# A change to a kernel

A Trainium2 kernel in Tile for eight cores. Each change is traced through the code before it is run; then its result is given, and at the end why.

## The inputs

From the reference program:

~~~python
kernel_name = 'mk_adaln_d1_jaxref_r8_6dfbe1'
~~~

The reference program's inputs, by name, type and shape, before any split over the cores:

~~~text
L0_attn_x: bfloat16 [4, 512, 128]
L0_attn_Wqkv: bfloat16 [384, 128]
L0_attn_bqkv: bfloat16 [384]
L0_attn_gq: bfloat16 [128]
L0_attn_gk: bfloat16 [128]
L0_attn_Wout: bfloat16 [128, 128]
L0_attn_bout: bfloat16 [128]
L0_attn_gout: bfloat16 [128]
L0_ffn_w_router: bfloat16 [8, 128]
L0_ffn_w_gate: bfloat16 [8, 256, 128]
L0_ffn_w_up: bfloat16 [8, 256, 128]
L0_ffn_w_down: bfloat16 [8, 128, 256]
L0_ffn_ln_gamma: bfloat16 [128]
L0_ffn_ln_beta: bfloat16 [128]
L0_c: bfloat16 [4, 128]
L0_wmod: bfloat16 [128, 768]
~~~

## The kernel

This version passes the check below. Lines that stand in the diff are not repeated here, as marked.

~~~python
import numpy as np
import concourse.bass as bass
from concourse import mybir
from concourse.libnrt import (
    PhysicalAddress,
    get_dma_mask_from_physical,
    logical_to_physical_core_id,
)
from concourse.masks import make_identity
F32 = mybir.dt.float32
BF16 = mybir.dt.bfloat16
ACT = mybir.ActivationFunctionType
ALU = mybir.AluOpType
P = 128
GROUPS = [list(range(8))]
NW = (4, 2, 2, 3, 4)
def input_shard_spec():
    return {
        "L0_attn_x": (("core_a", "core_b"), None, None),
        "L0_c": (("core_a", "core_b"), None),
    }
def _const_pack():
    eye = np.eye(P, dtype=np.float32)
    swap = np.roll(eye, 64, axis=1)
    kd_head = (np.arange(P) % 64) // 4
    vd_head = np.arange(P) // 8
    mask = (kd_head[:, None] == vd_head[None, :]).astype(np.float32)
    mask16 = (kd_head[:, None] == np.arange(16)[None, :]).astype(np.float32)
    return np.concatenate([eye, swap, 0.5 * eye, mask, mask16], axis=1)
def _rope():
    inv = 1.0 / (10000.0 ** (np.arange(0, 8, 2, dtype=np.float32) / 8.0))
    f = np.outer(np.arange(512, dtype=np.float32), inv).astype(np.float32)
# ... lines 33 to 47 stand in the diff
    def as_row(ap):
        return ap.rearrange("(o d) -> o d", o=1)
    def as_col(ap):
        return ap.rearrange("(p o) -> p o", o=1)
    with (
        tc.sbuf_pool(name="sb", bufs=1) as sb,
        tc.sbuf_pool(name="wk", bufs=3) as wk,
# ... lines 55 to 62 stand in the diff
            psml = p1.tile([P, 512], F32, tag="sml", name="psml")
            pdm = p1.tile([P, 512], F32, tag="dm", name="pdm")
            used = [0]
            def small(w, name):
                used[0] += w
                return psml[:, used[0] - w : used[0]]
            xs = t_([P, 4, P], BF16, "xs")
            ccol = t_([P, 1], BF16, "ccol")
            wmod = t_([P, 768], BF16, "wmod")
            wq = t_([P, 3, P], BF16, "wq")
            ident = t_([P, P], BF16, "ident")
            cp = t_([P, 528], BF16, "cp")
            eyeswap, ihalf = cp[:, 0:256], cp[:, 256:384]
            mask, mask16 = cp[:, 384:512], cp[:, 512:528]
            bv = t_([1, P], BF16, "bv")
            cols = t_([P, 4], BF16, "cols")
            gob = t_([P, 2], BF16, "gob")
            bo = t_([1, P], BF16, "bo")
            gbt = t_([P, 2, P], BF16, "gbt")
            wo = t_([P, 2, P], BF16, "wo")
            wr = t_([8, P], BF16, "wr")
            ropek = t_([P, 2, 2, 256], BF16, "ropek")
            ropeq = t_([P, 2, 256], BF16, "ropeq")
            x_o = t_([P, 2, P], BF16, "x_o")
            wgT = t_([P, 1, 2048], BF16, "wgT")
            wuT = t_([P, 1, 2048], BF16, "wuT")
            wdT = t_([P, 2, 1024], BF16, "wdT")
            epsc = t_([P, 5], F32, "epsc")
            V.memset(epsc[:, 0:1], 1e-5)
            zt = t_([P, 512], BF16, "zt")
            V.memset(zt[:], 0.0)
            V.memset(epsc[:, 1:2], 1.1920929e-07)
            V.memset(epsc[:, 2:3], 1.1920929e-07 * 1e-12)
            V.memset(epsc[:, 3:4], float(np.exp(-1.0)))
# ... lines 97 to 135 stand in the diff
            def rsqrt(out, in_, scale, eps):
                n = in_.shape[-1]
                sd = wk.tile([P, 4], F32, name="sd")
                S.activation(sd[:, 0:n], in_, ACT.Sqrt, scale=scale, bias=eps)
                return lambda: V.reciprocal(out, sd[:, 0:n])
            keep_warm(4)
            halfp = T.partition_id() % 2
            keep_warm(NW[0])
            sw = t_([P, 2], F32, "sw")
            sc32 = t_([P, 1], F32, "sc32")
            sc2 = t_([P, 2], BF16, "sc2")
# ... lines 147 to 159 stand in the diff
            xn = t_([P, 4, P], BF16, "xn")
            hT = t_([P, 4, P], BF16, "hT")
            def norm(i):
                V.tensor_scalar(xn[:, i, :], xs[:, i, :], mv[:, i, 0:1], rs[:, i : i + 1], op0=ALU.subtract, op1=ALU.mult)
            for i in (0, 1):
                V.bn_stats(st[:, i, :], xs[:, i, :])
# ... lines 166 to 246 stand in the diff
            sqq = t_([P, 256], BF16, "sqq")
            prod = t_([P, 2, 2, 256], BF16, "prod")
# ... lines 249 to 285 stand in the diff
                G.tensor_scalar(w[1][:, 0:n], ab, 0.5, None, op0=ALU.max)
                G.tensor_tensor(out, w[0][:, 0:n], w[1][:, 0:n], op=ALU.mult)
            gac = t_([P, 3], F32, "gac")
            gates(gac[:, 0:1], ga_, gaa[:], 1)
            G.tensor_tensor(gac[:, 1:2], gac[:, 0:1], gob[:, 0:1], op=ALU.mult)
            G.tensor_tensor(gac[:, 2:3], gac[:, 1:2], gob[:, 1:2], op=ALU.mult)
            gbc = t_([P, 1], BF16, "gbc")
            G.tensor_copy(gbc[:], gac[:, 2:3])
# ... lines 294 to 301 stand in the diff
            pkv = A([P, 129], F32, "pkv")
            for i in range(4):
                T.matmul(pkv[:], lhsT=kf[:, i, :], rhs=v1[:, i, :], start=(i == 0), stop=(i == 3))
            kvm = t_([P, 144], BF16, "kvm")
# ... lines 306 to 343 stand in the diff
            V.reciprocal(rden[:], den[:])
            at = t_([P, 2, P], BF16, "at")
            atT = t_([P, 256], BF16, "atT")
            paT = [A([P, P], BF16, f"paT{i}") for i in range(2)]
            po = [A([P, 256], F32, f"po{i}") for i in range(2)]
            for i in range(2):
                V.tensor_tensor(at[:, i, :].rearrange("p (h e) -> p h e", h=16), pden[:, i, 0:128].rearrange("p (h e) -> p h e", h=16), rden[:, i, :].unsqueeze(2).to_broadcast([P, 16, 8]), op=ALU.mult)
# ... lines 351 to 357 stand in the diff
            V.tensor_copy(atT[:, 128:256], paT[1][:])
            so = t_([P, 2], F32, "so")
            junk = t_([P, P], BF16, "junk")
            rro = t_([P, 2], F32, "rro")
            x2 = t_([P, 2, P], F32, "x2")
            st2 = t_([P, 2, 6], F32, "st2")
            mv2 = t_([P, 2, 2], F32, "mv2")
            rs2 = t_([P, 2], F32, "rs2")
            xh = t_([P, 2, P], BF16, "xh")
            h2T = t_([P, 2, P], BF16, "h2T")
            x2b = t_([P, 2, P], F32, "x2b")
            lg = t_([P, 2, 8], F32, "lg")
            mx = t_([P, 2, 8], F32, "mx")
            sm = t_([P, 2, 1], F32, "sm")
            z = t_([P, 2, 8], F32, "z")
            th = t_([P, 2, 8], F32, "th")
            ge = t_([P, 2, 8], F32, "ge")
            rw = t_([P, 2, 8], BF16, "rw")
            ro = []
            for i in range(2):
                T.matmul(po[i][:], lhsT=atT[:, i * 128 : i * 128 + 128], rhs=woT[:], start=False, stop=True)
            for i in range(2):
# ... lines 380 to 392 stand in the diff
            G.tensor_copy(woR[:, 0, :], rt[:, 1, :])
            G.tensor_tensor(woR[:, 1, :], rt[:, 1, :], woR[:, 0, :], op=ALU.subtract)
            ppr = small(16, "ppr")
            for i in range(2):
                for k in range(2):
                    T.matmul(ppr[:, 8 * i : 8 * i + 8], lhsT=atT[:, i * 128 : i * 128 + 128], rhs=woR[:, k, :], start=(k == 0), stop=(k == 1))
            gbr = t_([P, P], F32, "gbr")
            gates(gbr[:], gr[:], gm[:], P)
            gbg = t_([P, P], F32, "gbg")
# ... lines 402 to 456 stand in the diff
                    T.matmul(prw[:, k, :], lhsT=rw[:, i, 4 * s + k : 4 * s + k + 1].to_broadcast([P, P]), rhs=ihalf, start=True, stop=True)
            def scale(i, s, a, b):
                rwb = wk.tile([P, 4, P], BF16, name="rwb")
                S.activation(rwb[:, a:b, :], prws[i, s][:, a:b, :], ACT.Copy)
                for k in range(a, b, 2):
                    G.tensor_tensor(xsc[:, i, 4 * s + k : 4 * s + k + 2, :], h2T[:, i : i + 1, :].to_broadcast([P, 2, P]), rwb[:, k : k + 2, :], op=ALU.mult)
            def scale_v(i):
                V.tensor_tensor(xsc[:, i, 0:2, :], h2T[:, i : i + 1, :].to_broadcast([P, 2, P]), prws[i, 0][:, 0:2, :], op=ALU.mult)
            def up(u):
                i, q = u // 4, u % 4
                pu_ = A([P, 4, P], F32, "pu_")
                for j in range(4):
                    T.matmul(pu_[:, j, :], lhsT=wuT[:, 0, (4 * q + j) * 128 : (4 * q + j) * 128 + 128], rhs=xsc[:, i, 2 * q + j // 2, :], start=True, stop=True)
                hh = hhs[u] = wk.tile([P, 4, P], BF16, name="hh")
                V.tensor_tensor(hh[:].rearrange("p j c -> p (j c)"), sgs[u][:], pu_[:].rearrange("p j c -> p (j c)"), op=ALU.mult)
            def down(u):
                i, q = u // 4, u % 4
                if q == 0:
                    ys.append(p1.tile([P, P], F32, tag=["dm", "sml"][i], name=f"y{i}"))
                for j in range(4):
                    e, c = 2 * q + j // 2, j % 2
                    T.matmul(ys[i][:], lhsT=hhs[u][:, j, :], rhs=wdT[:, c, e * 128 : e * 128 + 128], start=(q == 0 and j == 0), stop=(q == 3 and j == 3))
# ... lines 479 to 531 stand in the diff
            V.bn_aggr(mvy[:, 1, :], sty[:, 1, :])
# ... lines 533 to 553 stand in the diff
~~~

## The check

Each version is built for the chip and then run in the instruction-level simulator with its race detector on. The run must end, and the outputs must be finite and agree with the reference within bounds. A version can fail by a data race, a semaphore race, a deadlock, NaN or inf, wrong values, a read of memory that it has not written, or a refusal by the build. The simulator fills memory that was never written with NaN and refuses most reads of bytes that still belong to an earlier tile. Tile gives a tile its slot at its first write; tiles of one tag take their slots in the order in which the code first writes them, while other ready work may be reordered; a deadlock over slots is found when the kernel is built.

## Change 1, to the kernel above

~~~diff
--- before.py
+++ after.py
@@ -33,15 +33,18 @@
     c, s = np.tile(np.cos(f), (1, 32)), np.tile(np.sin(f), (1, 32))
     s[:, 64:] *= -1.0
     t = np.stack([c, s])
-    t = t.reshape(2, 2, P, 2, P).transpose(1, 4, 0, 3, 2)
-    return np.ascontiguousarray(t.reshape(2 * P, 512))
+    k = t.reshape(2, 2, P, 2, P).transpose(1, 4, 0, 3, 2)
+    q = t.reshape(2, 2, 256, P).transpose(1, 3, 0, 2)
+    return np.ascontiguousarray(k.reshape(2 * P, 512)), np.ascontiguousarray(q.reshape(2 * P, 512))
 def kernel(tc, ins, outs):
     import ml_dtypes
     nc = tc.nc
     V, S, T, G, SP = nc.vector, nc.scalar, nc.tensor, nc.gpsimd, nc.sync
     bf = ml_dtypes.bfloat16
     cpack_d = nc.inline_tensor(_const_pack().astype(bf), name="cpack")
-    rope_d = nc.inline_tensor(_rope().astype(bf), name="rope")
+    rope_k, rope_q = _rope()
+    ropek_d = nc.inline_tensor(rope_k.astype(bf), name="rope_k")
+    ropeq_d = nc.inline_tensor(rope_q.astype(bf), name="rope_q")
     x_d, out_d = ins["L0_attn_x"], outs[0]
     wqkv_d = ins["L0_attn_Wqkv"]
     bqkv_d = ins["L0_attn_bqkv"]
@@ -55,8 +58,8 @@
     ):
         def t_(shape, dt, name):
             return sb.tile(shape, dt, name=name)
-        gath = t_([P, 8, 256], BF16, "gath")
-        mine = t_([P, 256], BF16, "mine")
+        gath = [nc.dram_tensor(f"gath{i}", [8, P, P], BF16) for i in range(2)]
+        mine = [t_([P, P], BF16, f"mine{i}") for i in range(2)]
         with tc.manual_schedule(), tc.psum_pool(name="ps", bufs=6) as ps, tc.psum_pool(name="p1", bufs=1) as p1:
             def A(shape, dt, name):
                 return ps.tile(shape, dt, tag="a", name=name)
@@ -97,39 +100,34 @@
             V.memset(epsc[:, 4:5], -0.5)
             eps_ln, eps_rms, eps_q = epsc[:, 0:1], epsc[:, 1:2], epsc[:, 2:3]
             x_v = x_d[0, :, :].rearrange("(h p t) d -> p h t d", h=2, p=P, t=2)
+            warm = t_([P, 3], F32, "warm")
+            S.activation(warm[:, 0:1], eps_ln, ACT.Sqrt)
             with nc.allow_non_contiguous_dma(reason="small vectors"):
-                for h in range(2):
-                    SP.dma_start(xs[:, 2 * h : 2 * h + 2, :], x_v[:, h, :, :])
-                S.dma_start(ccol[:], as_col(ins["L0_c"][0, :]))
-                G.dma_start(wmod[:], ins["L0_wmod"][:, :])
+                G.dma_start(wmod[:, 0:256], ins["L0_wmod"][:, 0:256])
+                SP.dma_start(xs[:, 0:2, :], x_v[:, 0, :, :])
+                SP.dma_start(ccol[:], as_col(ins["L0_c"][0, :]))
+                SP.dma_start(xs[:, 2:4, :], x_v[:, 1, :, :])
                 SP.dma_start(wq[:], wqkv_d[:, :].rearrange("(j c) d -> c j d", j=3))
-                S.dma_start(cols[:, 0:2], bqkv_d[0:256].rearrange("(j p) -> p j", j=2))
-                S.dma_start(cols[:, 2:3], as_col(ins["L0_attn_gq"][:]))
-                S.dma_start(cols[:, 3:4], as_col(ins["L0_attn_gk"][:]))
+                SP.dma_start(cols[:, 0:2], bqkv_d[0:256].rearrange("(j p) -> p j", j=2))
                 SP.dma_start(cp[:], cpack_d[:, :])
-                SP.dma_start(ropek[:].rearrange("p h s t -> p h (s t)"), rope_d[:, :].rearrange("(h p) n -> p h n", h=2))
+                SP.dma_start(ropek[:].rearrange("p h s t -> p h (s t)"), ropek_d[:, :].rearrange("(h p) n -> p h n", h=2))
                 SP.dma_start(bv[:], as_row(bqkv_d[256:384]))
                 half = SP.partition_id() % 2
-                SP.dma_start(ropeq[:], rope_d[bass.ds(half * 128, 128), :].rearrange("p (s c) -> p s c", s=2))
-                SP.dma_start(x_o[:], x_d[0, bass.ds(half * 256, 256), :].rearrange("(p t) d -> p t d", t=2))
+                SP.dma_start(ropeq[:], ropeq_d[bass.ds(half * 128, 128), :].rearrange("p (s c) -> p s c", s=2))
+                SP.dma_start(x_o[:], x_d[0, bass.ds(half * 256, 256), :].rearrange("(t p) d -> p t d", t=2))
                 SP.dma_start(wo[:, 0, :], ins["L0_attn_Wout"][:, :])
                 SP.dma_start_transpose(wgT[:], ins["L0_ffn_w_gate"][:, :, :].rearrange("e f d -> (e f) d"))
                 SP.dma_start_transpose(wuT[:], ins["L0_ffn_w_up"][:, :, :].rearrange("e f d -> (e f) d"))
                 SP.dma_start_transpose(wdT[:], ins["L0_ffn_w_down"][:, :, :].rearrange("e d f -> (e d) f"))
-            warm = t_([P, 3], F32, "warm")
-            S.activation(warm[:, 0:1], eps_ln, ACT.Sqrt)
             make_identity(nc, ident[:])
-            onesf = t_([P, P], F32, "onesf")
-            V.memset(onesf[:], 1.0)
-            meanf = t_([P, P], F32, "meanf")
-            V.memset(meanf[:], -1.0 / P)
+            onesb = t_([P, P], BF16, "onesb")
+            V.memset(onesb[:], 1.0)
             ones_row = t_([1, P], BF16, "ones_row")
             V.memset(ones_row[:], 1.0)
             ones_col = t_([P, 1], BF16, "ones_col")
             V.memset(ones_col[:], 1.0)
             v1 = t_([P, 4, 129], BF16, "v1")
             V.memset(v1[:, :, 128:129], 1.0)
-            V.memset(gath[:], 0.0)
             def keep_warm(n, w=512):
                 for _ in range(n):
                     T.matmul(pdm[:, 0:w], lhsT=zt[:, 0:128], rhs=zt[:, 0:w], start=True, stop=True)
@@ -147,13 +145,14 @@
             st = t_([P, 4, 6], F32, "st")
             mv = t_([P, 4, 2], F32, "mv")
             rs = t_([P, 4], F32, "rs")
-            cf = t_([P, 1], F32, "cf")
             with nc.allow_non_contiguous_dma(reason="small vectors"):
+                G.dma_start(cols[:, 2:3], as_col(ins["L0_attn_gq"][:]))
+                G.dma_start(cols[:, 3:4], as_col(ins["L0_attn_gk"][:]))
+                G.tensor_tensor(sw[:, 0:1], epsc[:, 3:4], ccol[:], op=ALU.pow)
+                G.dma_start(wmod[:, 256:768], ins["L0_wmod"][:, 256:768])
+                G.dma_start(wr[:], ins["L0_ffn_w_router"][:, :])
                 G.dma_start(gob[:, 0:1], as_col(ins["L0_attn_gout"][:]))
-                G.tensor_copy(cf[:], ccol[:])
-                G.tensor_tensor(sw[:, 0:1], epsc[:, 3:4], cf[:], op=ALU.pow)
                 G.dma_start(gob[:, 1:2], as_col(ins["L0_attn_bout"][:]))
-                G.dma_start(wr[:], ins["L0_ffn_w_router"][:, :])
                 G.dma_start(bo[:], as_row(ins["L0_attn_bout"][:]))
                 for i, n in enumerate(["L0_ffn_ln_gamma", "L0_ffn_ln_beta"]):
                     G.dma_start(gbt[:, i, :], as_row(ins[n][:]).to_broadcast([P, P]))
@@ -166,81 +165,73 @@
             for i in (0, 1):
                 V.bn_aggr(mv[:, i, :], st[:, i, :])
             r01 = rsqrt(rs[:, 0:2], mv[:, 0:2, 1], 1.0, eps_ln)
-            for i in (2, 3):
-                V.bn_stats(st[:, i, :], xs[:, i, :])
+            V.bn_stats(st[:, 2, :], xs[:, 2, :])
+            V.tensor_scalar(sw[:, 1:2], sw[:, 0:1], 1.0, None, op0=ALU.add)
+            V.bn_stats(st[:, 3, :], xs[:, 3, :])
+            V.reciprocal(sw[:, 1:2], sw[:, 1:2])
             r01()
-            for i in (2, 3):
-                V.bn_aggr(mv[:, i, :], st[:, i, :])
+            V.bn_aggr(mv[:, 2, :], st[:, 2, :])
+            V.tensor_tensor(sc32[:], ccol[:], sw[:, 1:2], op=ALU.mult)
+            V.bn_aggr(mv[:, 3, :], st[:, 3, :])
             r23 = rsqrt(rs[:, 2:4], mv[:, 2:4, 1], 1.0, eps_ln)
+            V.tensor_copy(sc2[:, 0:1], sc32[:])
             norm(0)
-            V.tensor_scalar(sw[:, 1:2], sw[:, 0:1], 1.0, None, op0=ALU.add)
+            V.tensor_tensor(sc2[:, 1:2], sc32[:], sc2[:, 0:1], op=ALU.subtract)
             norm(1)
-            V.reciprocal(sw[:, 1:2], sw[:, 1:2])
             r23()
-            V.tensor_tensor(sc32[:], cf[:], sw[:, 1:2], op=ALU.mult)
             norm(2)
-            V.tensor_copy(sc2[:, 0:1], sc32[:])
             norm(3)
-            V.tensor_tensor(sc2[:, 1:2], sc32[:], sc2[:, 0:1], op=ALU.subtract)
             wT = t_([P, 384], BF16, "wT")
             pw = A([P, 384], F32, "pw")
+            ptr = [A([P, 2, P], BF16, f"ptr{h}") for h in range(2)]
+            def modcol(dst, blk, one=False):
+                for k in range(2):
+                    T.matmul(dst, lhsT=wmod[:, blk * 128 : blk * 128 + 128], rhs=sc2[:, k : k + 1], start=(k == 0), stop=(k == 1 and not one))
+                if one:
+                    T.matmul(dst, lhsT=ones_row[:], rhs=ones_row[0:1, 0:1], start=False, stop=True)
+            def flip(i):
+                T.transpose(ptr[i // 2][:, i % 2, :], xn[:, i, :], ident[:])
             ev, od = ident[:, bass.ds(0, 64, step=2)], ident[:, bass.ds(1, 64, step=2)]
             for j in range(2):
                 for b, m in enumerate([ev, od]):
                     T.matmul(pw[:, j * 128 + b * 64 : j * 128 + b * 64 + 64], lhsT=wq[:, j, :], rhs=m, start=True, stop=True)
             T.matmul(pw[:, 256:384], lhsT=wq[:, 2, :], rhs=ident[:], start=True, stop=True)
-            ptr = [A([P, 2, P], BF16, f"ptr{h}") for h in range(2)]
+            pm = small(5, "pm")
+            modcol(pm[:, 0:1], 0)
+            modcol(pm[:, 1:2], 1, True)
+            for i in range(4):
+                flip(i)
+            mcol = t_([P, 5], F32, "mcol")
+            S.activation(wT[:], pw[:], ACT.Copy)
+            S.activation(mcol[:, 0:2], pm[:, 0:2], ACT.Copy)
+            sa, ca1, sb_, cb1, ga_ = (mcol[:, i : i + 1] for i in range(5))
             pc = small(4, "pc")
             T.matmul(pc[0:64, 0:4], lhsT=ev, rhs=cols[:], start=True, stop=True)
             T.matmul(pc[64:128, 0:4], lhsT=od, rhs=cols[:], start=True, stop=True)
-            pwr = small(8, "pwr")
-            T.matmul(pwr[:, 0:8], lhsT=wr[:], rhs=ident[0:8, 0:8], start=True, stop=True)
-            S.activation(wT[:], pw[:], ACT.Copy)
+            S.activation(hT[:, 0:2, :], ptr[0][:], ACT.Identity, bias=sa, scale=ca1)
+            V.tensor_scalar(hT[:, 2:4, :], ptr[1][:], ca1, sa, op0=ALU.mult, op1=ALU.add)
             qc = t_([P, 4], F32, "qc")
             S.activation(qc[:], pc[:, 0:4], ACT.Copy)
             bq_, bk_, gq_, gk_ = (qc[:, i : i + 1] for i in range(4))
-            wrs = t_([P, 8], F32, "wrs")
-            S.activation(wrs[:], pwr[:, 0:8], ACT.Copy)
             Dk = t_([P, 2, P], BF16, "Dk")
             Dq = t_([P, 2, P], BF16, "Dq")
             Df = lambda D: D[:].rearrange("p s c -> p (s c)")
-            def flip(i):
-                T.transpose(ptr[i // 2][:, i % 2, :], xn[:, i, :], ident[:])
-            flip(0)
-            flip(1)
-            flip(2)
-            flip(3)
-            pm = small(5, "pm")
-            for j, blk in enumerate([0, 1, 3, 4, 2]):
-                for k in range(2):
-                    T.matmul(pm[:, j : j + 1], lhsT=wmod[:, blk * 128 : blk * 128 + 128], rhs=sc2[:, k : k + 1], start=(k == 0), stop=(k == 1))
-            pg = A([P, P], F32, "pg")
-            for k in range(2):
-                T.matmul(pg[:], lhsT=sc2[:, k : k + 1].to_broadcast([P, P]), rhs=wmod[:, 640:768], start=(k == 0), stop=(k == 1))
-            mcol = t_([P, 5], F32, "mcol")
-            mc1 = t_([P, 5], F32, "mc1")
-            S.activation(mcol[:], pm[:, 0:5], ACT.Copy)
-            S.activation(mc1[:], pm[:, 0:5], ACT.Identity, bias=onesf[:, 0:1])
-            gaa = t_([P, 1], F32, "gaa")
-            S.activation(gaa[:], pm[:, 4:5], ACT.Abs, scale=2.0)
-            sa, ca1, sb_, cb1, ga_ = mcol[:, 0:1], mc1[:, 1:2], mcol[:, 2:3], mc1[:, 3:4], mcol[:, 4:5]
-            S.activation(hT[:, 0:2, :], ptr[0][:], ACT.Identity, bias=sa, scale=ca1)
-            V.tensor_scalar(hT[:, 2:4, :], ptr[1][:], ca1, sa, op0=ALU.mult, op1=ALU.add)
             V.tensor_scalar(Df(Dk), eyeswap, gk_, None, op0=ALU.mult)
+            V.tensor_scalar(Df(Dq), eyeswap, gq_, None, op0=ALU.mult)
             pk = [A([P, 256], F32, f"pk{h}") for h in range(2)]
             pvv = A([P, 4, P], F32, "pvv")
             T.matmul(pvv[:], lhsT=ones_row[:], rhs=bv[:].unsqueeze(1).to_broadcast([1, 4, P]), start=True, stop=False)
-            gr = t_([P, P], F32, "gr")
-            gm = t_([P, P], F32, "gm")
-            S.activation(gr[:], pg[:], ACT.Copy)
-            S.activation(gm[:], pg[:], ACT.Abs, scale=2.0)
             hTf = hT[:].rearrange("p i c -> p (i c)")
             for h in range(2):
                 T.matmul(pk[h][:], lhsT=wT[:, 128:256], rhs=hTf[:, h * 256 : h * 256 + 256], start=True, stop=True)
             pq = A([P, 256], F32, "pq")
-            T.matmul(pq[:], lhsT=wT[:, 0:128], rhs=hTf[:, bass.ds(halfp * 256, 256)], start=True, stop=True)
+            T.matmul(pq[:], lhsT=wT[:, 0:128], rhs=hTf[:, bass.ds(halfp * 256, 256)].rearrange("p (b t a) -> p t a b", b=2, t=2), start=True, stop=True)
             for i in range(4):
                 T.matmul(pvv[:, i, :], lhsT=hT[:, i, :], rhs=wT[:, 256:384], start=False, stop=(i == 3))
+            for j, blk in enumerate([3, 4, 2]):
+                modcol(pm[:, 2 + j : 3 + j], blk, j == 1)
+            pwr = small(8, "pwr")
+            T.matmul(pwr[:, 0:8], lhsT=wr[:], rhs=ident[0:8, 0:8], start=True, stop=True)
             ke = t_([P, 2, 256], BF16, "ke")
             qe = t_([P, 256], BF16, "qe")
             sqk = t_([P, 2, 256], BF16, "sqk")
@@ -249,37 +240,47 @@
             prodq = t_([P, 2, 256], BF16, "prodq")
             kf = t_([P, 4, P], BF16, "kf")
             rk = t_([P, 4], F32, "rk")
+            gaa = t_([P, 1], F32, "gaa")
+            wrs = t_([P, 8], F32, "wrs")
+            gr = t_([P, P], F32, "gr")
+            gm = t_([P, P], F32, "gm")
             S.activation(ke[:, 0, :], pk[0][:], ACT.Identity, bias=bk_)
             V.tensor_scalar(ke[:, 1, :], pk[1][:], bk_, None, op0=ALU.add)
             for h in range(2):
                 S.activation(sqk[:, h, :], ke[:, h, :], ACT.Square)
+            S.activation(mcol[:, 2:5], pm[:, 2:5], ACT.Copy)
+            S.activation(gaa[:], pm[:, 4:5], ACT.Abs, scale=2.0)
+            S.activation(wrs[:], pwr[:, 0:8], ACT.Copy)
             for h in range(2):
                 V.tensor_tensor(prod[:, h, :, :], ke[:, h : h + 1, :].to_broadcast([P, 2, 256]), ropek[:, h, :, :], op=ALU.mult)
             V.tensor_scalar(qe[:], pq[:], bq_, None, op0=ALU.add)
-            V.tensor_scalar(Df(Dq), eyeswap, gq_, None, op0=ALU.mult)
             V.tensor_tensor(prodq[:], qe[:].unsqueeze(1).to_broadcast([P, 2, 256]), ropeq[:], op=ALU.mult)
             kr = [A([P, 2, P], F32, f"kr{h}") for h in range(2)]
             pssk = small(4, "pssk")
-            rks = []
-            for h in range(2):
+            def rotate(h):
                 for t in range(2):
                     for s in range(2):
                         T.matmul(kr[h][:, t, :], lhsT=prod[:, h, s, t * 128 : t * 128 + 128], rhs=Dk[:, s, :], start=(s == 0), stop=(s == 1))
-                for t in range(2):
-                    T.matmul(pssk[:, 2 * h + t : 2 * h + t + 1], lhsT=sqk[:, h, t * 128 : t * 128 + 128], rhs=ones_col[:], start=True, stop=True)
-                rks.append(rsqrt(rk[:, 2 * h : 2 * h + 2], pssk[:, 2 * h : 2 * h + 2], 1.0 / 128, eps_rms))
-                S.activation(v1[:, 2 * h : 2 * h + 2, 0:128], pvv[:, 2 * h : 2 * h + 2, :], ACT.Copy)
+            rotate(0)
+            for i in range(4):
+                T.matmul(pssk[:, i : i + 1], lhsT=sqk[:, i // 2, (i % 2) * 128 : (i % 2) * 128 + 128], rhs=ones_col[:], start=True, stop=True)
+            rotate(1)
+            S.activation(v1[:, 0:2, 0:128], pvv[:, 0:2, :], ACT.Copy)
+            rks = rsqrt(rk[:], pssk[:, 0:4], 1.0 / 128, eps_rms)
+            S.activation(v1[:, 2:4, 0:128], pvv[:, 2:4, :], ACT.Copy)
+            pg = A([P, P], F32, "pg")
+            for k in range(2):
+                T.matmul(pg[:], lhsT=sc2[:, k : k + 1].to_broadcast([P, P]), rhs=wmod[:, 640:768], start=(k == 0), stop=(k == 1))
             pqr = A([P, 256], F32, "pqr")
             for s in range(2):
                 T.matmul(pqr[:], lhsT=Dq[:, s, :], rhs=prodq[:, s, :], start=(s == 0), stop=(s == 1))
-            rks[0]()
-            V.tensor_scalar(kf[:, 0, :], kr[0][:, 0, :], 0.0, rk[:, 0:1], op0=ALU.max, op1=ALU.mult)
-            rks[1]()
-            S.activation(kf[:, 1, :], kr[0][:, 1, :], ACT.Relu, scale=rk[:, 1:2])
-            V.tensor_scalar(kf[:, 2, :], kr[1][:, 0, :], 0.0, rk[:, 2:3], op0=ALU.max, op1=ALU.mult)
-            S.activation(kf[:, 3, :], kr[1][:, 1, :], ACT.Relu, scale=rk[:, 3:4])
+            rks()
+            for i in range(1, 4):
+                V.tensor_scalar(kf[:, i, :], kr[i // 2][:, i % 2, :], 0.0, rk[:, i : i + 1], op0=ALU.max, op1=ALU.mult)
+            S.activation(kf[:, 0, :], kr[0][:, 0, :], ACT.Relu, scale=rk[:, 0:1])
+            V.tensor_tensor(sqq[:], qe[:], qe[:], op=ALU.mult)
             qfT = t_([P, 256], BF16, "qfT")
-            V.tensor_scalar(qfT[:], pqr[:], 0.0, None, op0=ALU.max)
+            S.activation(qfT[:], pqr[:], ACT.Relu)
             def gates(out, g, ab, n):
                 w = [wk.tile([P, P], F32, name=f"gw{k}") for k in range(2)]
                 G.tensor_scalar(w[0][:, 0:n], g, 0.0, -0.5, op0=ALU.is_ge, op1=ALU.add)
@@ -294,8 +295,11 @@
             wrf = t_([P, 2, 8], F32, "wrf")
             G.tensor_scalar(wrf[:, 0, :], wrs[:], cb1, None, op0=ALU.mult)
             G.tensor_scalar(wrf[:, 1, :], wrs[:], sb_, None, op0=ALU.mult)
+            wfh = t_([P, 2, 16], BF16, "wfh")
+            wff = wrf[:].rearrange("p a b -> p (a b)")
+            G.tensor_copy(wfh[:, 0, :], wff)
+            G.tensor_tensor(wfh[:, 1, :], wff, wfh[:, 0, :], op=ALU.subtract)
             G.tensor_scalar(wo[:, 1, :], wo[:, 0, :], gac[:, 1:2], None, op0=ALU.mult)
-            G.tensor_tensor(sqq[:], qe[:], qe[:], op=ALU.mult)
             pxo = A([P, 256], BF16, "pxo")
             for i in range(2):
                 T.transpose(pxo[:, i * 128 : i * 128 + 128], x_o[:, i, :], ident[:])
@@ -306,38 +310,42 @@
             V.tensor_scalar(kvm[:, 128:144], mask16, pkv[:, 128:129], None, op0=ALU.mult)
             V.tensor_tensor(kvm[:, 0:128], pkv[:, 0:128], mask, op=ALU.mult)
             pwo = A([P, 256], F32, "pwo")
-            for b in range(2):
-                T.matmul(pwo[:, b * 128 : b * 128 + 128], lhsT=wo[:, b, :], rhs=ident[:], start=True, stop=True)
+            T.matmul(pwo[:, 0:128], lhsT=wo[:, 0, :], rhs=ident[:], start=True, stop=True)
             pss = small(2, "pss")
             for i in range(2):
                 T.matmul(pss[:, i : i + 1], lhsT=sqq[:, i * 128 : i * 128 + 128], rhs=ones_col[:], start=True, stop=True)
-            pct = small(16, "pct")
-            T.matmul(pct[:, 0:8], lhsT=meanf[:], rhs=wrf[:, 0, :], start=True, stop=True)
-            T.matmul(pct[:, 8:16], lhsT=onesf[:], rhs=wrf[:, 1, :], start=True, stop=True)
+            eq = t_([P, 2], F32, "eq")
+            S.activation(eq[:], pss[:, 0:2], ACT.Sqrt, scale=1e-12 / 128, bias=eps_q)
+            xoT = t_([P, 256], BF16, "xoT")
+            S.activation(xoT[:], pxo[:], ACT.Copy)
+            gr = t_([P, P], F32, "gr")
+            gm = t_([P, P], F32, "gm")
+            S.activation(gr[:], pg[:], ACT.Copy)
+            S.activation(gm[:], pg[:], ACT.Abs, scale=2.0)
+            keep_warm(NW[1], 128)
+            pden = A([P, 2, 144], F32, "pden")
+            for i in range(2):
+                T.matmul(pden[:, i, :], lhsT=qfT[:, i * 128 : i * 128 + 128], rhs=kvm[:], start=True, stop=True)
+            T.matmul(pwo[:, 128:256], lhsT=wo[:, 1, :], rhs=ident[:], start=True, stop=True)
             pbo = small(128, "pbo")
             T.matmul(pbo[0:1, :], lhsT=gbc[:], rhs=ident[:], start=True, stop=True)
-            eq = t_([P, 2], F32, "eq")
-            S.activation(eq[:], pss[:, 0:2], ACT.Sqrt, scale=1e-12 / 128, bias=eps_q)
-            cc1 = t_([P, 2, 8], F32, "cc1")
-            S.activation(cc1[:].rearrange("p a b -> p (a b)"), pct[:, 0:16], ACT.Copy)
+            pct = small(16, "pct")
+            for k in range(2):
+                T.matmul(pct[:, 0:16], lhsT=onesb[:], rhs=wfh[:, k, :], start=(k == 0), stop=(k == 1))
             bor = t_([1, P], BF16, "bor")
             S.activation(bor[:], pbo[0:1, :], ACT.Copy)
             woT = t_([P, 256], BF16, "woT")
             S.activation(woT[:], pwo[:], ACT.Copy)
-            xoT = t_([P, 256], BF16, "xoT")
-            S.activation(xoT[:], pxo[:], ACT.Copy)
-            keep_warm(NW[1], 256)
-            pden = A([P, 2, 144], F32, "pden")
-            for i in range(2):
-                T.matmul(pden[:, i, :], lhsT=qfT[:, i * 128 : i * 128 + 128], rhs=kvm[:], start=True, stop=True)
+            cc1 = t_([P, 2, 8], F32, "cc1")
+            S.activation(cc1[:, 0, :], pct[:, 0:8], ACT.Copy, scale=-1.0 / 128)
+            S.activation(cc1[:, 1, :], pct[:, 8:16], ACT.Copy)
             wrc = t_([P, 3, 8], F32, "wrc")
             G.tensor_tensor(wrc[:, 0, :], cc1[:, 0, :], wrf[:, 0, :], op=ALU.add)
-            G.tensor_scalar(wrc[:, 1, :], wrc[:, 0, :], gac[:, 1:2], None, op0=ALU.mult)
-            G.tensor_scalar(wrc[:, 2, :], wrc[:, 0, :], gac[:, 2:3], None, op0=ALU.mult)
-            wrh = t_([P, 2, 8], BF16, "wrh")
-            wrl = t_([P, 2, 8], BF16, "wrl")
-            G.tensor_copy(wrh[:], wrc[:, 0:2, :])
-            G.tensor_tensor(wrl[:], wrc[:, 0:2, :], wrh[:], op=ALU.subtract)
+            G.tensor_tensor(wrc[:, 1:3, :], wrc[:, 0:1, :].to_broadcast([P, 2, 8]), gac[:, 1:3].unsqueeze(2).to_broadcast([P, 2, 8]), op=ALU.mult)
+            wrh = t_([P, 3, 8], BF16, "wrh")
+            wrl = t_([P, 3, 8], BF16, "wrl")
+            G.tensor_copy(wrh[:], wrc[:])
+            G.tensor_tensor(wrl[:], wrc[:], wrh[:], op=ALU.subtract)
             den = t_([P, 2, 16], F32, "den")
             V.tensor_tensor(den[:], pden[:, :, 128:144], eq[:].unsqueeze(2).to_broadcast([P, 2, 16]), op=ALU.add)
             rden = t_([P, 2, 16], F32, "rden")
@@ -351,7 +359,7 @@
             for i in range(2):
                 T.matmul(po[i][:, 0:128], lhsT=ones_row[:], rhs=bo[:], start=True, stop=False)
                 T.matmul(po[i][:, 128:256], lhsT=ones_row[:], rhs=bor[:], start=False, stop=False)
-            keep_warm(NW[2], 256)
+            keep_warm(NW[2], 128)
             for i in range(2):
                 T.transpose(paT[i][:], at[:, i, :], ident[:])
             S.activation(atT[:, 0:128], paT[0][:], ACT.Copy)
@@ -380,13 +388,14 @@
                 S.activation(junk[:], po[i][:, 0:128], ACT.Square, accum_out=so[:, i : i + 1])
                 ro.append(rsqrt(rro[:, i : i + 1], so[:, i : i + 1], 1.0 / 128, eps_rms))
             pc2 = small(32, "pc2")
-            T.matmul(pc2[:, 0:8], lhsT=onesf[:], rhs=wrc[:, 2, :], start=True, stop=True)
+            T.matmul(pc2[:, 0:8], lhsT=onesb[:], rhs=wrh[:, 2, :], start=True, stop=False)
+            T.matmul(pc2[:, 0:8], lhsT=onesb[:], rhs=wrl[:, 2, :], start=False, stop=True)
             T.matmul(pc2[:, 8:16], lhsT=wo[:, 0, :], rhs=wrh[:, 1, :], start=True, stop=False)
             T.matmul(pc2[:, 8:16], lhsT=wo[:, 0, :], rhs=wrl[:, 1, :], start=False, stop=True)
             for i in range(2):
                 T.matmul(pc2[:, 16 + 8 * i : 24 + 8 * i], lhsT=xoT[:, i * 128 : i * 128 + 128], rhs=wrh[:, 0, :], start=True, stop=False)
                 T.matmul(pc2[:, 16 + 8 * i : 24 + 8 * i], lhsT=xoT[:, i * 128 : i * 128 + 128], rhs=wrl[:, 0, :], start=False, stop=True)
-            keep_warm(NW[3], 512)
+            keep_warm(NW[3], 128)
             rt = t_([P, 4, 8], F32, "rt")
             S.activation(rt[:].rearrange("p a b -> p (a b)"), pc2, ACT.Copy)
             woR = t_([P, 2, 8], BF16, "woR")
@@ -402,55 +411,68 @@
             G.tensor_tensor(gbg[:], gbr[:], gbt[:, 0, :], op=ALU.mult)
             gbb = t_([P, P], F32, "gbb")
             G.tensor_tensor(gbb[:], gbr[:], gbt[:, 1, :], op=ALU.mult)
-            keep_warm(NW[4], 512)
-            r2 = []
+            keep_warm(NW[4], 128)
             def resid(i):
                 V.scalar_tensor_tensor(x2[:, i, :], po[i][:, 128:256], rro[:, i : i + 1], x_o[:, i, :], op0=ALU.mult, op1=ALU.add)
             def normed(i):
                 V.tensor_scalar(xh[:, i, :], x2[:, i, :], mv2[:, i, 0:1], rs2[:, i : i + 1], op0=ALU.subtract, op1=ALU.mult)
+            def logit_a(i):
+                V.scalar_tensor_tensor(lg[:, i, :], lg[:, i, :], rro[:, i : i + 1], rt[:, 2 + i, :], op0=ALU.mult, op1=ALU.add)
+            def logit_b(i):
+                V.scalar_tensor_tensor(lg[:, i, :], lg[:, i, :], rs2[:, i : i + 1], cc1[:, 1, :], op0=ALU.mult, op1=ALU.add)
+            def modulated(i):
+                V.tensor_scalar(h2T[:, i, :], ptr2[i][:], cb1, sb_, op0=ALU.mult, op1=ALU.add)
+            def middle(i):
+                V.tensor_scalar(sm[:, i, :], mx[:, i, 0:1], mx[:, i, 1:2], -0.5, op0=ALU.add, op1=ALU.mult)
+                V.tensor_scalar(ge[:, i, :], lg[:, i, :], mx[:, i, 1:2], None, op0=ALU.is_ge)
+            def tanh(i):
+                S.activation(th[:, i, :], lg[:, i, :], ACT.Tanh, bias=sm[:, i, :])
+            def weight(i):
+                V.scalar_tensor_tensor(rw[:, i, :], th[:, i, :], 1.0, ge[:, i, :], op0=ALU.add, op1=ALU.mult)
             ro[0]()
             resid(0)
             ro[1]()
             V.bn_stats(st2[:, 0, :], x2[:, 0, :])
+            V.tensor_tensor(lg[:], ppr[:, 0:16].rearrange("p (i e) -> p i e", i=2), rt[:, 0:1, :].to_broadcast([P, 2, 8]), op=ALU.add)
+            V.bn_aggr(mv2[:, 0, :], st2[:, 0, :])
+            r20 = rsqrt(rs2[:, 0:1], mv2[:, 0, 1:2], 1.0, eps_ln)
+            S.activation(warm[:, 1:2], mv2[:, 0, 1:2], ACT.Silu)
             resid(1)
-            V.bn_aggr(mv2[:, 0, :], st2[:, 0, :])
-            r2.append(rsqrt(rs2[:, 0:1], mv2[:, 0, 1:2], 1.0, eps_ln))
+            logit_a(0)
+            r20()
             V.bn_stats(st2[:, 1, :], x2[:, 1, :])
-            V.tensor_tensor(lg[:], ppr[:, 0:16].rearrange("p (i e) -> p i e", i=2), rt[:, 0:1, :].to_broadcast([P, 2, 8]), op=ALU.add)
+            normed(0)
+            logit_b(0)
+            ptr2 = [A([P, P], BF16, f"ptr2{i}") for i in range(2)]
+            T.transpose(ptr2[0][:], xh[:, 0, :], ident[:])
             V.bn_aggr(mv2[:, 1, :], st2[:, 1, :])
-            r2.append(rsqrt(rs2[:, 1:2], mv2[:, 1, 1:2], 1.0, eps_ln))
-            S.activation(warm[:, 1:2], mv2[:, 1, 1:2], ACT.Silu)
-            r2[0]()
-            V.scalar_tensor_tensor(lg[:, 0, :], lg[:, 0, :], rro[:, 0:1], rt[:, 2, :], op0=ALU.mult, op1=ALU.add)
-            normed(0)
-            r2[1]()
-            V.scalar_tensor_tensor(lg[:, 1, :], lg[:, 1, :], rro[:, 1:2], rt[:, 3, :], op0=ALU.mult, op1=ALU.add)
+            ve = t_([P, 1], F32, "ve")
+            G.tensor_scalar(ve[:], mv2[:, 1, 1:2], 1e-5, None, op0=ALU.add)
+            G.tensor_tensor(rs2[:, 1:2], ve[:], epsc[:, 4:5], op=ALU.pow)
+            V.max(mx[:, 0, :], lg[:, 0, :])
+            modulated(0)
+            middle(0)
+            tanh(0)
+            logit_a(1)
+            weight(0)
             normed(1)
-            ptr2 = [A([P, P], BF16, f"ptr2{i}") for i in range(2)]
-            for i in range(2):
-                T.transpose(ptr2[i][:], xh[:, i, :], ident[:])
-            V.scalar_tensor_tensor(lg[:, 0, :], lg[:, 0, :], rs2[:, 0:1], cc1[:, 1, :], op0=ALU.mult, op1=ALU.add)
-            V.tensor_scalar(h2T[:, 0, :], ptr2[0][:], cb1, sb_, op0=ALU.mult, op1=ALU.add)
-            V.scalar_tensor_tensor(lg[:, 1, :], lg[:, 1, :], rs2[:, 1:2], cc1[:, 1, :], op0=ALU.mult, op1=ALU.add)
-            V.max(mx[:, 0, :], lg[:, 0, :])
-            V.tensor_scalar(h2T[:, 1, :], ptr2[1][:], cb1, sb_, op0=ALU.mult, op1=ALU.add)
-            V.max(mx[:, 1, :], lg[:, 1, :])
-            G.tensor_copy(gath[:, 0, 0:16], x2[:, 0, 0:16])
+            logit_b(1)
+            T.transpose(ptr2[1][:], xh[:, 1, :], ident[:])
+            SP.dma_start(gath[0][0, 0:1, 0:8], xh[0:1, 0, 0:8])
             for i in range(2):
                 G.tensor_tensor(x2b[:, i, :], x2[:, i, :], gbb[:], op=ALU.add)
-            V.tensor_tensor(sm[:], mx[:, :, 0:1], mx[:, :, 1:2], op=ALU.add)
-            V.tensor_tensor(ge[:], lg[:], mx[:, :, 1:2].to_broadcast([P, 2, 8]), op=ALU.is_ge)
-            V.scalar_tensor_tensor(z[:], lg[:], 2.0, sm[:].to_broadcast([P, 2, 8]), op0=ALU.mult, op1=ALU.subtract)
             ys = []
             xsc = t_([P, 2, 8, P], BF16, "xsc")
             sgs, prws, hhs = {}, {}, {}
+            pgs, pus = {}, {}
             def gate(u):
                 i, q = u // 4, u % 4
-                pg_ = A([P, 4, P], F32, "pg_")
+                pgs[u] = A([P, 4, P], F32, "pg_")
                 for j in range(4):
-                    T.matmul(pg_[:, j, :], lhsT=wgT[:, 0, (4 * q + j) * 128 : (4 * q + j) * 128 + 128], rhs=h2T[:, i, :], start=True, stop=True)
-                sg = sgs[u] = t_([P, 512], BF16, f"sg{u}")
-                S.activation(sg[:], pg_[:], ACT.Silu)
+                    T.matmul(pgs[u][:, j, :], lhsT=wgT[:, 0, (4 * q + j) * 128 : (4 * q + j) * 128 + 128], rhs=h2T[:, i, :], start=True, stop=True)
+            def silu(u):
+                sgs[u] = t_([P, 512], BF16, f"sg{u}")
+                S.activation(sgs[u][:], pgs[u][:], ACT.Silu)
             def spread(i, s):
                 prw = prws[i, s] = A([P, 4, P], F32, "prw")
                 for k in range(4):
@@ -479,53 +501,60 @@
             sty = t_([P, 2, 6], F32, "sty")
             mvy = t_([P, 2, 2], F32, "mvy")
             yg = t_([P, 2, P], F32, "yg")
-            yf = t_([P, P], F32, "yf")
             sdy = t_([P, 2], F32, "sdy")
             rry = t_([P, 2], F32, "rry")
             nmy = t_([P, 1], F32, "nmy")
-            gate(0)
-            gate(1)
-            S.activation(th[:], z[:], ACT.Tanh, scale=0.5)
-            V.scalar_tensor_tensor(rw[:], th[:], 1.0, ge[:], op0=ALU.add, op1=ALU.mult)
+            for u in range(4):
+                gate(u)
+            silu(0)
             spread(0, 0)
             scale_v(0)
+            V.max(mx[:, 1, :], lg[:, 1, :])
+            modulated(1)
+            middle(1)
+            spread(0, 1)
             scale(0, 0, 2, 4)
-            gate(2)
-            spread(0, 1)
+            silu(1)
             scale(0, 1, 0, 4)
-            gate(3)
             up(0)
             gate(4)
+            silu(2)
+            tanh(1)
+            weight(1)
+            silu(3)
             up(1)
-            down(0)
             spread(1, 0)
             scale(1, 0, 0, 4)
+            down(0)
             up(2)
+            gate(5)
+            silu(4)
+            up(3)
+            spread(1, 1)
+            silu(5)
+            scale(1, 1, 0, 4)
             down(1)
-            gate(5)
-            spread(1, 1)
-            scale(1, 1, 0, 4)
-            up(3)
+            gate(6)
+            silu(6)
+            up(4)
             down(2)
-            gate(6)
-            up(4)
+            up(5)
+            gate(7)
+            silu(7)
+            S.activation(warm[:, 2:3], sgs[7][:, 0:1], ACT.Sqrt, scale=0.0, bias=eps_ln)
             down(3)
-            S.activation(yf[:], ys[0][:], ACT.Copy)
-            gate(7)
-            up(5)
-            V.bn_stats(sty[:, 0, :], yf[:])
+            up(6)
+            V.bn_stats(sty[:, 0, :], ys[0][:])
             V.bn_aggr(mvy[:, 0, :], sty[:, 0, :])
             G.tensor_scalar(sdy[:, 0:1], mvy[:, 0, 1:2], 1e-5, None, op0=ALU.add)
             G.tensor_tensor(rry[:, 0:1], sdy[:, 0:1], epsc[:, 4:5], op=ALU.pow)
             G.tensor_scalar(nmy[:], mvy[:, 0, 0:1], rry[:, 0:1], -1.0, op0=ALU.mult, op1=ALU.mult)
-            S.activation(warm[:, 2:3], sgs[7][:, 0:1], ACT.Sqrt, scale=0.0, bias=eps_ln)
-            S.activation(yg[:, 0, :], yf[:], ACT.Identity, scale=rry[:, 0:1], bias=nmy[:])
+            S.activation(yg[:, 0, :], ys[0][:], ACT.Identity, scale=rry[:, 0:1], bias=nmy[:])
             G.tensor_tensor(yg[:, 0, :], yg[:, 0, :], gbg[:], op=ALU.mult)
-            G.tensor_tensor(mine[:, 0:128], yg[:, 0, :], x2b[:, 0, :], op=ALU.add)
+            G.tensor_tensor(mine[0][:], yg[:, 0, :], x2b[:, 0, :], op=ALU.add)
             down(4)
-            up(6)
+            up(7)
             down(5)
-            up(7)
             down(6)
             down(7)
             V.bn_stats(sty[:, 1, :], ys[1][:])
@@ -533,21 +562,24 @@
             S.activation(sdy[:, 1:2], mvy[:, 1, 1:2], ACT.Sqrt, bias=eps_ln)
             V.scalar_tensor_tensor(yg[:, 1, :], ys[1][:], mvy[:, 1, 0:1], gbg[:], op0=ALU.subtract, op1=ALU.mult)
             V.reciprocal(rry[:, 1:2], sdy[:, 1:2])
-            V.scalar_tensor_tensor(mine[:, 128:256], yg[:, 1, :], rry[:, 1:2], x2b[:, 1, :], op0=ALU.mult, op1=ALU.add)
-        with tc.collective(replica_groups=GROUPS, shared_outs=[gath[:]], sems=1) as cc:
-            (recv,) = cc.sems
+            V.scalar_tensor_tensor(mine[1][:], yg[:, 1, :], rry[:, 1:2], x2b[:, 1, :], op0=ALU.mult, op1=ALU.add)
+        with tc.collective(replica_groups=GROUPS, shared_outs=[g[:] for g in gath], sems=2) as cc:
             for arm in tc.SwitchCoreId([mybir.EngineType.Pool], n=512):
                 rank = arm.logical % 8
                 base = arm.logical - rank
                 phys = [logical_to_physical_core_id(base + r, arm.node_id_4, trn_type="TRN2") for r in range(8)]
                 me = phys[rank]
                 if rank == 0:
-                    cc.wait_entry_barrier(synchronizes=[gath[:]])
+                    cc.wait_entry_barrier(synchronizes=[g[:] for g in gath])
                     total = sum(bin(get_dma_mask_from_physical(p, me)).count("1") for p in phys[1:])
-                    cc.wait_inc(recv, total, acquire=[gath[:]])
+                    for i in range(2):
+                        cc.wait_inc(cc.sems[i], total, acquire=[gath[i][:]])
                 else:
                     pa = PhysicalAddress.from_phys(phys[0])
-                    cc.remote_dma(gath[:, rank, :], mine[:], remote_sem=recv, pid=pa.pnc, routing_id=pa.rid, dma_engine_mask=get_dma_mask_from_physical(me, phys[0]))
-        o_v = out_d[:, :, :].rearrange("b (h p t) d -> p (b h) (t d)", h=2, p=P, t=2)
-        SP.dma_start(o_v[:, 0, :], mine[:])
-        SP.dma_start(o_v[:, 1:8, :], gath[:, 1:8, :])
+                    for i in range(2):
+                        cc.remote_dma(gath[i][rank], mine[i][:], remote_sem=cc.sems[i], pid=pa.pnc, routing_id=pa.rid, dma_engine_mask=get_dma_mask_from_physical(me, phys[0]))
+        o_v = out_d[:, :, :].rearrange("b (h t p) d -> t (b h) p d", h=2, p=P, t=2)
+        for i in range(2):
+            SP.dma_start(o_v[i, 0], mine[i][:])
+        for i in range(2):
+            SP.dma_start(o_v[i, 1:8], gath[i][1:8])
~~~

### Trace

1. The hunks, in order.
   - The rope table is split into `rope_k` and a natural-order `rope_q`.
   - `gath` moves from one SBUF tile to two DRAM tensors [8,128,128]; `mine` becomes two [128,128] tiles.
   - Loads are reordered, `wmod` arrives in two pieces, `onesf`/`meanf` become `onesb`, and `V.memset(gath[:], 0.0)` goes.
   - `cf` goes, and the small Pool loads move.
   - `pm`, `pc`, `pwr`, `pg`, `pvv` are reordered; q columns are permuted.
   - k/q features are redistributed between V and S; `gr`/`gm` are declared twice.
   - The router constants use bf16 high/low pairs.
   - The tail is split per token tile, with a new `gate`/`silu`/`up`/`down` order.
   - The collective uses two semaphores, and output views are by 128-token tile.

2. Token order of q. `xs[p, 2h+t]` holds token 256h+2p+t, so a half of `hTf` has position b*128+p for token 2p+b. The new rhs `"p (b t a) -> p t a b"` gives a=64. Position b*128+t*64+a goes to output t*128+2a+b, which is the token offset. First: b=t=a=0 gives 0; middle: b=1,t=0,a=63 gives 127; last gives 255. `ropeq_d` rows are h*128+d with columns s*256+token. `x_o` uses `(t p)`, and `o_v` uses `(h t p)`. All four agree. Keys keep the old order with the old `ropek`, and the sum over keys does not depend on order. The rhs has one partition dimension and three free ones, 256 elements, partition from dim 0.

3. Modulation columns. `pm` 0 and 1 take `wmod` blocks 0 and 1, inside the first DMA's columns 0:256. Then j=0,1,2 write columns 2,3,4 from blocks 3,4,2, after the second DMA. The +1 comes from a K=1 matmul `ones_row` by `ones_row[0:1, 0:1]`, for columns 1 and 3. `stop` is withheld at k=1 when `one` is set. `sa, ca1, sb_, cb1, ga_` index 0..4 correctly. `S.activation(mcol[:, 2:5], ...)` precedes the readers.

4. Does a `start` in `psml` wipe an open group? The Trainium skill's PSUM page says a first matmul clears bits, not data, over the bank and quadrants. Each `modcol` and `pc2` group is issued contiguously on T, with none left open when the next one starts. `small` widths sum to 5+4+8+4+2+128+16+32+16 = 215 of 512. `pwo` is split, and its second start leaves the first 128 columns' data intact. `po` and `pvv` each start once in their own bank.

5. Six slots of tag "a", by first write: `pw, ptr0, ptr1, pvv, pk0, pk1` fill them. `pq` waits for `wT`; `kr0` and `kr1` wait for the two `hT` reads; `pg` and `pqr` wait for the `ke` reads; `pxo` waits for `qe`. `pkv` needs `v1` and `kf`, whose reads free `pvv`, `kr0`, `kr1`, giving `pkv, pwo, pden`. `po0, po1, paT0, paT1` then take the slots of `pqr, pxo, pg, pkv`, freed by `qfT`, `xoT`, `gr`/`gm` and `kvm`. None of these reads waits on the tile that wants the slot.

6. Tail slots. `ptr2` takes those of `pwo` and `pden`; four gates take those of `paT` and `po`. `spread(0,0)` needs `modulated(0)`; `spread(0,1)` and `up(0)` take slots freed by `modulated(1)` and `silu(0)`, both issued earlier. `gate(4)` is met by `silu(1)` or the `prw` reads. On S, `silu(4)` follows `scale(1,0)`, whose `spread(1,0)` precedes `gate(5)` on T. `hh` has three slots: `up(3)` follows `down(0)`, `up(4)` follows `down(1)`, and `up(7)` follows `down(4)`. No cycle.

7. Names. `cf`, `mc1`, `r2`, `yf`, `onesf`, `meanf` lose their definition or use, and no printed line still reads an undefined one. The first `gr`/`gm` pair is never written, so takes no slot; the second pair is written by S before `gates(gbr[:], gr[:], gm[:], P)`. `z` is merely unused.

8. Router. `tanh(lg - (m1+m2)/2)` equals the old half-scaled `z`, with `sm` now carrying the factor -0.5. `logit_a(i)` precedes `logit_b(i)`, then `V.max`. `rs2[:, 1:2]` is written by G as (var+1e-5)^-0.5 before `normed(1)`. `pct` sums high plus low; -1/128 is applied to the first eight columns. G reads no PSUM, and each V instruction has at most one PSUM tensor.

9. Collective. Senders use semaphore i for `gath[i]`, the receiver waits `total` on each, and the acquire names that tensor. No DMA of one half can fill the other's count. The stub `SP.dma_start(gath[0][0, 0:1, 0:8], ...)` touches row 0; arrivals touch rows 1..7, so they are disjoint.

10. Who writes `gath[i][1:8]` on ranks 1..7? Nothing: the removed memset gave zeros there, yet `SP.dma_start(o_v[i, 1:8], gath[i][1:8])` runs on all ranks. On rank 0 every row read is written by its sender and acquired. Ranks 1..7 already put zeros and a misplaced own block in the output, so only rank 0's output can be compared. Their copy now moves unwritten DRAM bytes into an output that cannot matter for values. Whether the simulator treats that plain DRAM copy as a fault stays open; the Trainium skill does not say.

11. Weighing. Token order, banks, slots and semaphores all hold. The riskiest new access is the read of `gath[i][1:8]`; on rank 0 `cc.wait_inc(cc.sems[i], total, acquire=[gath[i][:]])` closes it. On other ranks it remains the one way to fail, as an unwritten read or NaN. The forecast is a narrow pass.

Verdict before the run: it passes the check (chance of passing: 59 in 100).

### Result

The version produced NaN or inf.

~~~text
concourse.bass_interp.WorkerFailure: Worker process crashed during simulation: 4 (exit code 1), 6 (exit code 1)
Worker 4 raised bass_rust.NonfiniteError: gath0 has 114688 nan elements, 100%
(The other workers' errors are in this exception's `raised`, and on stderr.)
~~~

## Trying a fix

Step 10 found it. `gath0` is `gath[0]`; 114688 = 7*128*128 is exactly `gath[0][1:8]`, which workers 4 and 6, as non-zero ranks, copy without any writer. `gath[1][1:8]` has the same gap. Both need the removed zeros back, ordered before the entry barrier.

~~~diff
--- before.py
+++ after.py
@@ -459,4 +459,7 @@
             logit_b(1)
             T.transpose(ptr2[1][:], xh[:, 1, :], ident[:])
+            for g in gath:
+                SP.dma_start(g[1:5].rearrange("r p d -> p r d"), zt[:].rearrange("p (r d) -> p r d", r=4))
+                SP.dma_start(g[5:8].rearrange("r p d -> p r d"), zt[:, 0:384].rearrange("p (r d) -> p r d", r=3))
             SP.dma_start(gath[0][0, 0:1, 0:8], xh[0:1, 0, 0:8])
             for i in range(2):
~~~

Four DMAs from the zeroed `zt` cover rows 1 to 4 and 5 to 7 of both tensors, so every rank reads finite bytes. The new risk is on rank 0, where local zeros and remote arrivals touch the same rows. No tile is added. A race report that the crash hid remains possible, so a pass is likely but not certain. Chance of passing: 83 in 100.

The patched version passed the check.

The run confirms that, once rows 1 to 7 of both tensors have a local writer, the check passes, with no race reported between the zeros and the arrivals on rank 0; the patched version was not run on a chip. The patch cures the fault. It gives up nothing of the change's layout, but adds four SP DMAs ahead of the stub, on rank 0 too. No other place needs mending.

## Why change 1 failed

The deciding rule comes from the check: memory never written holds NaN, and a version fails by NaN or by a read of memory that it has not written. Before the change `V.memset(gath[:], 0.0)` gave the gather buffer a writer on every core, so the copy of rows 1 to 7, which stands outside the rank arms, read finite bytes on all ranks.

On a chip only the checker objects: ranks 1..7 would copy leftover bytes into output blocks that passing versions fill with placeholder zeros; rank 0 receives its rows.

The trace in hindsight. Step 10 found the exact read and the removed memset, then left open "Whether the simulator treats that plain DRAM copy as a fault". No skill page was needed: the text of the check decides it. Step 10 also took comfort in an output that "cannot matter for values"; agreement with the reference is only one of the conditions, and the run stopped on the NaN in the copy's source.

Step 11 repeated this by calling the read "the one way to fail" and still forecasting a pass, although no schedule supplies a writer on ranks 1..7, so the failure was certain. Step 10 had already found that nothing writes those rows on ranks 1..7; setting this against the text of the check would have settled it.

The stub of step 9 does touch row 0 only, so it fills none of the missing rows. The counts in steps 2 and 4, including the 215 columns, hold on recount.

To carry over. When a change removes a fill or moves a gather buffer to fresh memory, list for each rank who writes the rows that rank later copies out, non-receiving ranks included. A copy that reads an unwritten row as a float type is a certain failure in this simulator, even where the copied values are not used.
